# A change to a kernel

A Trainium2 kernel in Tile. Each change is traced through the code before it is run; then its result is given, and at the end why.

## The inputs

From the reference program:

~~~python
kernel_name = 'mk_decoder_postln_d2_seqx_r4_07ccd0'
~~~

The reference program's inputs, by name, type and shape:

~~~text
x: float32 [16, 128, 256]
ctx_1024: float32 [16, 128, 256]
mask_Bx1x1xS2_if1: int32 [16, 1, 1, 128]
L0_attn_c_attn_w: float32 [768, 256]
L0_attn_c_attn_b: float32 [768]
L0_attn_q2l_w: float32 [32, 16]
L0_attn_q2l_b: float32 [32]
L0_attn_kv2l_w: float32 [32, 16]
L0_attn_kv2l_b: float32 [32]
L0_attn_l2o_w: float32 [16, 32]
L0_attn_l2o_b: float32 [16]
L0_attn_wqk_w: float32 [32, 32]
L0_attn_wqk_b: float32 [32]
L0_attn_cproj_w: float32 [256, 256]
L0_attn_cproj_b: float32 [256]
L0_xattn_Wq: float32 [256, 256]
L0_xattn_bq: float32 [256]
L0_xattn_Wk: float32 [256, 256]
L0_xattn_bk: float32 [256]
L0_xattn_Wv: float32 [256, 256]
L0_xattn_bv: float32 [256]
L0_xattn_ln_gamma: float32 [256]
L0_xattn_ln_beta: float32 [256]
L0_ffn_w_gate: float32 [704, 256]
L0_ffn_w_up: float32 [704, 256]
L0_ffn_w_down: float32 [256, 704]
L1_attn_w_attn: float32 [512, 256]
L1_attn_b_attn: float32 [512]
L1_attn_w_k2: float32 [256, 256]
L1_attn_b_k2: float32 [256]
L1_attn_w_proj: float32 [256, 256]
L1_attn_b_proj: float32 [256]
L1_xattn_Wq: float32 [256, 256]
L1_xattn_bq: float32 [256]
L1_xattn_Wk: float32 [256, 256]
L1_xattn_bk: float32 [256]
L1_xattn_Wv: float32 [256, 256]
L1_xattn_bv: float32 [256]
L1_xattn_Wo: float32 [256, 256]
L1_xattn_bo: float32 [256]
L1_xattn_W1: float32 [256, 1024]
L1_xattn_b1: float32 [1024]
L1_xattn_W2: float32 [1024, 256]
L1_xattn_b2: float32 [256]
L1_xattn_g1: float32 [256]
L1_xattn_be1: float32 [256]
L1_xattn_g2: float32 [256]
L1_xattn_be2: float32 [256]
L1_ffn_weight: float32 [256, 256]
L1_ffn_bias: float32 [256]
~~~

## The kernel

This version passes the check below. Parts that the changes do not touch are left out, as marked.

~~~python
from contextlib import ExitStack
import concourse.bass as bass
import concourse.tile as tile
from concourse import mybir
from concourse.masks import make_causal_mask, make_identity
from concourse._compat import with_exitstack
F32 = mybir.dt.float32
BF16 = mybir.dt.bfloat16
I32 = mybir.dt.int32
U32 = mybir.dt.uint32
AF = mybir.ActivationFunctionType
ALU = mybir.AluOpType
AX = mybir.AxisListType
B, T, D, H, HD, LAT = 16, 128, 256, 16, 16, 32
P = 128
NS = 4
W3 = 3 * 4
VW = HD + 1
FF = 704
# ... lines 20 to 33 stand in the diff
        out[name] = slice(at, at + n)
        at += n
    return out, at
COL, NCOL = _places(COLS)
# ... lines 38 to 44 stand in the diff
    ("w_x0q", (P, 2, D)), ("w_x0kv", (P, 2, 2 * D)),
    ("w_gate", (P, NFC, D)), ("w_up", (P, NFC, D)), ("w_down", (P, 2, FF)),
    ("w_a1qk", (P, 2, 2 * 512)), ("w_a1k2", (P, 2, 512)), ("w_a1p", (P, 2, D)),
    ("w_x1q", (P, 2, 512)), ("w_x1k", (P, 2, 512)), ("w_x1v", (P, 2, H * VW)), ("w_x1o", (P, 2, D)),
    ("w_1", (P, 2, HID)), ("w_2", (P, 8, D)),
    ("w_f1", (P, 2, D)),
]
class Clock:
# ... lines 53 to 65 left out
    def run(self, eng, out, ins, cost, after=0.0):
        at = self.free[eng]
        k = self.key(out)
        for by, when in (self.wrote.get(k, (eng, 0.0)), self.read.get(k, (eng, 0.0))):
            at = max(at, when + 0.06 if by != eng else 0.0)
        for i in ins:
            by, when = self.wrote.get(self.key(i), (eng, 0.0))
            at = max(at, when + 0.06 if by != eng or eng == "GP" else 0.0)
# ... lines 74 to 79 left out
    def load(self, out, size, small=False):
        self.free["Q"] += size * P / (0.2e6 if not small else 0.1e6)
        self.wrote[self.key(out)] = ("Q", self.free["Q"])
# ... lines 83 to 89 left out
class Timed:
# ... lines 91 to 94 left out
    def fill(self, out, ins):
        bank = self._c.fresh.pop(Clock.key(out), None)
        if bank is None or self.filler is None:
            return
        lhsT, rhs = self.filler
        cost = 512 / 2400.0 * 1.04
        for _ in range(int(0.7 * self._c.wait(out, ins) / cost)):
            self._c.run("PE", bank, (), cost, 0.17)
            self._e.matmul(bank, lhsT=lhsT, rhs=rhs, start=True, stop=True)
    def _cost(self, op, out, ins, silu=False):
        n = max([_cols(out)] + [_cols(i) for i in ins])
        if self._n == "PE":
            lhsT, rhs = ins
            full = lhsT.dtype == F32
            cols = _cols(rhs)
# ... lines 110 to 151 left out
def decoder_kernel(ctx: ExitStack, tc: tile.TileContext, a: dict, out: bass.AP):
    nc = tc.nc
    clock = Clock()
    V, S, PE, GP = (
        Timed(clock, n, e) for n, e in (("V", nc.vector), ("S", nc.scalar), ("PE", nc.tensor), ("GP", nc.gpsimd))
    )
    const = ctx.enter_context(tc.tile_pool(name="const", bufs=1))
    own = ctx.enter_context(tc.tile_pool(name="own", bufs=1))
    wk = ctx.enter_context(tc.tile_pool(name="wk", bufs=2))
# ... lines 161 to 164 left out
    def load(name, queue, shape=None, src=None):
        w[name] = const.tile(list(shape or a[name].shape), F32, tag=name, name=name)
        queue.dma_start(out=w[name], in_=a[name] if src is None else src)
        clock.load(w[name], 4 * _cols(w[name]))
    def load_heads(name, at=0, n=H, queue=nc.sync):
        if name not in w:
            w[name] = const.tile([P, 2, a[name].shape[2] // 2], F32, tag=name, name=name)
        src = a[name][:, :, 32 * at : 32 * (at + n)].rearrange("p k (h d) -> p k h d", d=32)
        for kc in range(2):
            queue.dma_start(
                out=w[name][:, kc, HD * at : HD * (at + n)].rearrange("p (h d) -> p h d", d=HD),
                in_=src[:, kc, :, :HD],
            )
            clock.load(w[name], 4 * HD * n, True)
    incoming = {}
    def load_input(b):
        t = wk.tile([P, 2, P], F32, tag="xin", name=f"xT_in_{b}", bufs=3)
        nc.sync.dma_start(out=t, in_=a["xT"][:, :, b * T : (b + 1) * T])
        u = wk.tile([P, D], F32, tag="x0", name=f"x_in_{b}", bufs=3)
        nc.sync.dma_start(out=u, in_=a["x"][b])
        if b < NS:
            clock.load(t, 8 * P)
            clock.load(u, 4 * D)
        incoming[b] = (t, u)
    def raw(pool, tag, shape, src, queue, **kw):
        t = pool.tile(list(shape), F32, tag=tag, name=f"raw_{tag}", **kw)
# ... lines 191 to 196 stand in the diff
    for name in ("w_q2l", "w_q2l_p"):
        load(name, nc.scalar)
    for name in ("cosT", "sinT"):
        load(name, nc.sync)
    raw_v = raw(wk, "e", (P, 2, D), a["w_qkv"][:, :, 2 * D :], nc.scalar, bufs=8)
    raw_l2o = raw(own, "D0", (P, 4 * VW), a["w_l2o"], nc.sync)
    for name in ("w_kv2l", "w_kv2l_p", "w_wqk"):
        load(name, nc.sync)
    rows = const.tile([P, NROW], F32, tag="rows", name="rows")
    nc.gpsimd.dma_start(out=rows, in_=a["rows"].partition_broadcast(P))
    clock.load(rows, 4 * NROW)
    load_input(1)
# ... lines 209 to 219 stand in the diff
    load("w_cproj", nc.sync)
    for name in ("w_x0kv", "w_x0q", "blk"):
        load(name, nc.sync)
    cols = w["cols"]
    def col(name, i=0):
        s = COL[name].start + i
        return cols[:, s : s + 1]
    def row(name):
        return rows[:, ROW[name]]
    ident = const.tile([P, P], F32, tag="ident", name="ident")
# ... lines 230 to 234 left out
    GP.memset(cm, 0.0)
    nc.gpsimd.affine_select(
        out=cm, in_=cm, compare_op=ALU.is_ge, fill=-1e30, base=0, pattern=[[-1, P]], channel_multiplier=1
    )
    GP.tensor_copy(causal, cm)
    strict = const.tile([P, P], F32, tag="strict", name="strict")
    GP.memset(strict, 1.0)
    nc.gpsimd.affine_select(
        out=strict, in_=strict, compare_op=ALU.is_gt, fill=0.0, base=0, pattern=[[1, P]], channel_multiplier=-1
# ... lines 244 to 270 stand in the diff
            parity[:, o : o + 1], ident.rearrange("p (g o d) -> p o g d", o=2, d=HD)[:, o], AX.XY, ALU.add
        )
    GP.tensor_scalar(parity_half, parity, 0.5, None, ALU.mult)
    ones3 = const.tile([P, P], BF16, tag="ones3", name="ones3")
    GP.memset(ones3, 1.0)
# ... lines 276 to 287 stand in the diff
        return turns[name] % n
    rings = {}
    def ring(pool, tag, bufs, shape, dtype, name):
        t = pool.tile(shape, dtype, tag=tag, name=name, bufs=bufs)
        held = rings.setdefault(tag, [])
        if len(held) >= bufs:
            old = min(held, key=clock.done)
            held.remove(old)
            clock.read[Clock.key(t)] = ("", clock.done(old))
        held.append(t)
        return t
    def psum(pool, tag, shape, name, dtype=F32):
        t = ring(pool, tag, 4, [P, 512], F32, "ps_" + name)
        clock.fresh[Clock.key(t)] = t[:, :]
# ... lines 302 to 307 left out
        if len(shape) == 2:
            v = v.rearrange("p (a b) -> p a b", b=shape[1])
        elif len(shape) == 3:
            v = v.rearrange("p (a b c) -> p a b c", b=shape[1], c=shape[2])
        return v
    def bank(shape, name, dtype=F32):
        return psum(ps_p, "p", shape, name, dtype)
    def work(tag, bufs, shape, name, dtype=F32):
        return ring(wk, tag, bufs, shape, dtype, name)
    def mine(s, tag, shape, name, dtype=F32):
# ... lines 318 to 323 stand in the diff
        mv = small(2, "bnmv", f"mv_{name}")
        V.bn_aggr(mv, st)
        ve = small(1, "ve", f"ve_{name}")
        GP.tensor_scalar(ve, mv[:, 1:2], EPS, None, ALU.add)
        r = small(1, "rstd", f"rstd_{name}")
        GP.tensor_tensor(r, ve, half, ALU.pow)
        return mv[:, 0:1], r
    def layernorm(dst, h, name):
# ... lines 332 to 335 left out
        S.activation(dst, h, AF.Identity, bias=mr, scale=r)
# ... lines 337 to 341 left out
    xs = {}
    def new_x(b, s, name):
        k = turn(f"x{s}", 2)
        return mine(s, f"x{k}_", [P, D], f"x_{name}_{b}")
    def transposed(src, n_chunks, dst, name):
        for c0 in range(0, n_chunks, 4):
            n = min(4, n_chunks - c0)
            t = bank((n, P), f"tr_{name}_{c0}")
# ... lines 350 to 372 stand in the diff
        def begin(ss, transposed_):
            for r in range(4):
                if masked is None:
                    PE.matmul(
                        ss[r], lhsT=ident_b, rhs=causal.unsqueeze(1).to_broadcast([P, 4, P]), start=True, stop=False
                    )
# ... lines 379 to 395 left out
        left = [small(16, "left", f"left{i}_{name}").rearrange("p (r c) -> p r c", c=4) for i in range(2)]
# ... lines 397 to 420 left out
        for r in range(4):
            e.append(work("e", 8, [P, 4, P], f"e_{name}_{r}"))
            S.activation(e[r], st[r], AF.Exp)
            if masked is None:
                GP.affine_select(
                    out=e[r], in_=e[r], compare_op=ALU.is_ge, fill=0.0, base=0, pattern=[[0, 4], [1, P]],
                    channel_multiplier=-1,
# ... lines 428 to 442 left out
        for c in range(4):
            PE.transpose(t[:, c * P : (c + 1) * P], ys[:, c, :], ident)
        no = 2 if pairs else 1
        t = t.rearrange("p (o n d) -> p o n d", o=no, d=32)
        ri = small(16, "ri", f"ri_{name}").rearrange("p (o n d) -> p o n d", o=no, d=1)
        V.reciprocal(ri, t[:, :, :, HD : HD + 1])
        y = mine(s, "y", [P, D], f"y_{name}")
        V.tensor_tensor(
            y.rearrange("p (n o d) -> p o n d", o=no, d=HD), t[:, :, :, :HD],
# ... lines 452 to 458 stand in the diff
    def features(y, s, name):
        yield "PE", "p", y
# ... lines 461 to 471 stand in the diff
    def to_grid(dst, src, n, size, top, least, magic, low, name):
        width = n * size
        s3 = src.rearrange("p (n s) -> p n s", s=size)
        am, sc, rc = (small(n, k, f"{k}_{name}", 2) for k in ("am", "sc", "rc"))
        V.tensor_reduce(am, s3, AX.X, ALU.max, apply_absolute_value=True)
        V.tensor_scalar(sc, am, 1.0 / top, least, ALU.mult, ALU.max)
        V.reciprocal(rc, sc)
# ... lines 479 to 487 left out
        if low is None:
            ab = work("ft", 1, [P, width], f"ft_{name}")
            S.activation(ab, xn, AF.Abs)
            V.scalar_tensor_tensor(xn, ab, -(2.0**-23), xn, ALU.mult, ALU.add)
        V.tensor_tensor(xn, xn, st, ALU.add)
        V.tensor_tensor(xn, xn, st, ALU.subtract)
        V.tensor_tensor(
            dst.rearrange("p (n s) -> p n s", s=size), x3, sc.unsqueeze(2).to_broadcast([P, n, size]), ALU.mult
        )
    def fp4(dst, src, width, name):
        to_grid(dst, src, width // 16, 16, 6.0, 1e-12, 1.5 * 2.0**22, 1.0 - 2.0**-23, name)
# ... lines 499 to 505 stand in the diff
        for kc in range(2):
            for oc in range(2):
                PE.transpose(t[:, 2 * kc + oc, :], raw_v[:, kc, oc * P : (oc + 1) * P], ident)
        vT = work("e", 8, [P, 4, P], "fold_vT")
        S.copy(vT, t)
        yield "PE", "p"
        t = bank((P,), "fold_k")
        PE.transpose(t, w["w_kv2l"], ident)
# ... lines 514 to 517 left out
        PE.matmul(p, lhsT=kT, rhs=raw_l2o, start=True, stop=True)
# ... lines 519 to 523 left out
        for kc in range(2):
            p = bank((H * VW,), f"fold_w{kc}")
            for oc in range(2):
                PE.matmul(
                    p[:, oc * 8 * VW : (oc + 1) * 8 * VW], lhsT=vT[:, 2 * kc + oc, :], rhs=m, start=True, stop=True
                )
            S.copy(wv[:, kc, :], p)
# ... lines 531 to 537 stand in the diff
                at = (2 * oc + i) * 4 * VW
                PE.matmul(
# ... lines 540 to 562 stand in the diff
        return v
    def l0_attn(b, s):
# ... lines 565 to 574 stand in the diff
        k = mine(s, "C", [P, 4, P], f"k0_{b}")
        rot = mine(s, "D", [P, 4, P], f"rot_{b}")
        for what, at, dst in (("q2l", 0, rot), ("kv2l", 2, k)):
            yield "PE", "p2", qk
            ps = [bank((4, P), f"lat{i}_{what}_{b}") for i in range(2)]
            for i in range(2):
# ... lines 581 to 588 left out
            for half_ in range(2):
                for i, (bias, tab) in enumerate(((what, cos), (what + "_p", sin))):
                    V.scalar_tensor_tensor(
                        ro[i][:, half_::2, :], ps[half_][:, i::2, :], col(bias), tab, ALU.add, ALU.mult
                    )
            GP.tensor_tensor(dst, ro[0], ro[1], ALU.add)
        yield "PE", "p", rot
        p = bank((4, P), f"qfk_{b}")
        PE.matmul(p, lhsT=w["w_wqk"], rhs=rot, start=True, stop=True)
# ... lines 598 to 613 stand in the diff
        t = mine(s, "ctx", [P, 2, P], f"ctx_{name}_{b}")
        nc.sync.dma_start(out=t, in_=a["ctxT"][:, :, b * T : (b + 1) * T])
        clock.wrote[clock.key(t)] = ("Q", max(clock.free["PE"], clock.free["Q"]) + 2.5)
        return t
# ... lines 618 to 627 stand in the diff
        for c in range(2):
            PE.matmul(
                p2[:, c, :], lhsT=kv[:, c * P : (c + 1) * P], rhs=kv[:, D + c * P : D + (c + 1) * P],
                start=True, stop=True,
            )
# ... lines 633 to 642 stand in the diff
            PE.matmul(p3[:, c, :], lhsT=qT[:, c, :], rhs=bd[:, c, :], start=True, stop=True)
# ... lines 644 to 650 stand in the diff
    gu = const.tile([P, 2, 2, FF], F32, tag="gu", name="gu")
    down = const.tile([P, NFC, D], F32, tag="down", name="qw_down")
    wf = const.tile([P, 2, D], F32, tag="qw_f1", name="qw_f1")
    def quantised_weights():
        yield ("V",)
        downs = []
        for which, name in enumerate(("w_gate", "w_up")):
            for t, i, j in raws[name]:
# ... lines 659 to 661 left out
                p = bank((4, P), f"wt_{name}_{j}")
                for jj in range(2):
                    for kc in range(2):
                        PE.transpose(p[:, 2 * kc + jj, :], q[:, jj * D + kc * P : jj * D + (kc + 1) * P], ident)
                n = min(2 * P, FF - j * P)
                for kc in range(2):
                    S.copy(
                        gu[:, which, kc, j * P : j * P + n],
# ... lines 670 to 690 stand in the diff
        for j in range(2):
            q = work("t2", 3, [P, D], f"raw_f1_{j}")
            nc.sync.dma_start(out=q, in_=a["w_f1"][:, j, :])
            yield ("V",)
            fp6(q, q, D, f"wf1_{j}")
            yield "PE", "p"
            transposed(q, 2, wf[:, :, j * P : (j + 1) * P], f"wf1_{j}")
    def l0_ffn(b, s):
# ... lines 699 to 701 left out
        qT = yield from features(q, s, f"xq_{b}")
        h = mine(s, "A", [P, FF], f"hh_{b}")
        w2 = FF // 2
        for j in range(2):
            cs = slice(j * w2, (j + 1) * w2)
            yield "PE", "p2", qT
            pg, pu = (bank((w2,), f"{n}_{b}_{j}") for n in ("pg", "pu"))
            for which, p in enumerate((pg, pu)):
                for kc in range(2):
                    PE.matmul(p, lhsT=qT[:, kc, :], rhs=gu[:, which, kc, cs], start=(kc == 0), stop=(kc == 1))
            si = work("silu", 1, [P, w2], f"silu_{b}_{j}")
            S.activation(si, pg, AF.Silu)
            V.tensor_tensor(h[:, cs], si, pu, ALU.mult)
# ... lines 715 to 741 stand in the diff
        qa = mine(s, "A", [P, 2, P], f"a1qa_{b}")
# ... lines 743 to 758 stand in the diff
                ALU.mult, ALU.add,
            )
        v = values(s, f"a1_{b}")
# ... lines 762 to 768 stand in the diff
        V.tensor_tensor(
            er[: P - 1, :, 0:4:3, :], ahead[: P - 1, :].rearrange("p (n o d) -> p n o d", o=2, d=HD),
            y[: P - 1, :].rearrange("p (n o d) -> p n o d", o=2, d=HD), ALU.subtract,
        )
        ss = quad(f"ma_{b}")
        rs = [slice(32 * r, 32 * r + 32) for r in range(4)]
# ... lines 775 to 778 left out
        for r in range(4):
# ... lines 780 to 782 left out
            else:
                S.copy(m[r], ss[r])
                GP.affine_select(
                    out=m[r], in_=m[r], compare_op=ALU.is_gt, fill=0.0, base=0, pattern=[[0, 4], [1, P]],
                    channel_multiplier=-1,
# ... lines 788 to 790 left out
        for i in range(2):
# ... lines 792 to 794 left out
                        p[32 * j : 32 * j + 32, i, :],
                        lhsT=er[: P - 1, 4 * i + j, 2 * o : 2 * o + 2, :].rearrange("p o d -> p (o d)"),
                        rhs=m[j][: P - 1, 2 * o + i, :], start=(o == 0), stop=False,
                    )
            PE.matmul(p[:, i, :], lhsT=y[:, i * P : (i + 1) * P], rhs=ident, start=False, stop=True)
        release("e", m)
# ... lines 801 to 807 stand in the diff
        mi = work("mi", 2, [P, P], f"mi_{b}", I32)
        nc.sync.dma_start(out=mi, in_=a["mask"][:, b * T : (b + 1) * T].partition_broadcast(P))
        q = mine(s, "B", [P, 2, P], f"x1q_{b}")
        k = mine(s, "C", [P, 4, P], f"x1k_{b}")
        yield "PE", "p", ctx_
        mb = work("mb", 2, [P, P], f"mb_{b}")
        V.tensor_scalar(mb, mi, 0.0, None, ALU.not_equal)
# ... lines 815 to 840 stand in the diff
        for i in range(2):
# ... lines 842 to 856 stand in the diff
        yield from layernorm_affine(z, h, "g2", xb, f"x1j_{b}")
        xs[b] = new_x(b, s, "x1")
# ... lines 859 to 869 stand in the diff
    def stages(b, s):
        ctx_ = context(b, s, "")
        yield from l0_attn(b, s)
        yield from l0_xattn(b, s, ctx_)
        yield from l0_ffn(b, s)
        yield from l1_attn(b, s)
        yield from l1_xattn(b, s, ctx_)
        yield from l1_ffn(b, s)
# ... lines 878 to 881 left out
    def release(name, tiles):
        if name == "place":
            name = f"place{NS - 1}"
        at = max(clock.done(t) for t in tiles)
        free[name].extend([at] * (B if name in ("gu", "wv") else 1))
    class Run:
        def __init__(self, age, gen, need):
            self.age, self.gen, self.need, self.ready = age, gen, need, 0.0
        def start(self):
            at = clock.free[self.need[0]]
            tiles = [clock.wrote.get(clock.key(n), ("", 0.0))[1] + 0.06 for n in self.need[1:] if not isinstance(n, str)]
            at = max([at] + (tiles or [self.ready]))
            for n in self.need[1:]:
                if not isinstance(n, str):
                    continue
                if n == "quad" or n[0] == "p" and n in ("p", "p2"):
                    held = sorted(clock.done(t) for t in rings.get("s" if n == "quad" else "p", []))
                    k = 4 if n == "quad" else int(n[1:] or 1)
                    if len(held) == 4:
                        at = max(at, held[k - 1])
                elif not free[n]:
                    return None
                else:
                    at = max(at, min(free[n]))
            return at
        def step(self):
            for n in self.need[1:]:
                if isinstance(n, str) and n in free:
                    free[n].remove(min(free[n]))
            clock.last = 0.0
            self.need = next(self.gen, None)
            self.ready = clock.last
# ... lines 914 to 920 stand in the diff
        for name in ("w_x1q", "w_x1k"):
            load_heads(name)
        for name in ("w_x1v", "w_x1o", "w_1", "w_2"):
            load(name, nc.sync)
        runs = [Run(-1, fold_values(), ("PE",)), Run(0.5, quantised_weights(), ("V",))]
        runs += [Run(b, stages(b, b % NS), ("PE", f"place{b % NS}")) for b in range(B)]
        while runs:
            able = [(r.start(), r.age, r) for r in runs]
            able = [r for r in able if r[0] is not None]
            first = min(r[0] for r in able)
# ... lines 931 to 934 left out
def _arrays(i):
# ... lines 936 to 939 left out
    def heads32(m):
        o = np.zeros((H, 32) + m.shape[1:], f)
        o[:, :HD] = m.reshape((H, HD) + m.shape[1:])
        return o.reshape((512,) + m.shape[1:])
# ... lines 944 to 949 left out
    def ones17(m, one):
        o = np.full(m.shape[:-1] + (H, VW), one, f)
        o[..., :HD] = m.reshape(m.shape[:-1] + (H, HD))
        return o.reshape(m.shape[:-1] + (H * VW,))
    swap = np.arange(LAT) ^ 1
    L0 = {k[8:]: v for k, v in i.items() if k.startswith("L0_attn_")}
    X0 = {k[9:]: v for k, v in i.items() if k.startswith("L0_xattn_")}
    A1 = {k[8:]: v for k, v in i.items() if k.startswith("L1_attn_")}
    X1 = {k[9:]: v for k, v in i.items() if k.startswith("L1_xattn_")}
    inv = (f(1.0) / f(10000.0) ** (np.arange(0, LAT, 2, dtype=f) / f(LAT))).astype(f)
    ang = np.repeat(np.outer(np.arange(T, dtype=f), inv).astype(f), 2, axis=-1)
    sign = np.where(np.arange(LAT) % 2 == 0, f(-1), f(1))
# ... lines 962 to 987 stand in the diff
        return split(o)
    l2o = np.zeros((LAT, VW), f)
    l2o[:, :HD] = L0["l2o_w"].T
    wa = A1["w_attn"]
    out = {
        "xT": split(i["x"].reshape(-1, D).T), "x": i["x"], "ctxT": split(i["ctx_1024"].reshape(-1, D).T),
# ... lines 994 to 1000 stand in the diff
        "w_wqk": diag(L0["wqk_w"].T, 4), "w_l2o": diag(l2o, 4), "w_cproj": split(L0["cproj_w"].T),
        "w_x0q": split(X0["Wq"].T), "w_x0kv": split(np.concatenate([X0["Wk"], X0["Wv"]], 0).T),
        "w_gate": pad(i["L0_ffn_w_gate"]), "w_up": pad(i["L0_ffn_w_up"]), "w_down": split(i["L0_ffn_w_down"]),
        "w_a1qk": split(np.concatenate([heads32(wa[:D]), heads32(wa[D:])], 0).T),
        "w_a1k2": split(heads32(A1["w_k2"]).T), "w_a1p": split(A1["w_proj"].T),
        "w_x1q": split(heads32(X1["Wq"].T).T), "w_x1k": split(heads32(X1["Wk"].T).T),
        "w_x1v": split(ones17(X1["Wv"], 0.0)), "w_x1o": split(X1["Wo"]),
        "w_1": split(X1["W1"]), "w_2": split(X1["W2"]),
# ... lines 1009 to 1020 left out
    for name, shape in ARRAYS:
# ... lines 1022 to 1030 left out
~~~

## The check

Each version is built for the chip and then run in the instruction-level simulator with its race detector on. The run must end, and the outputs must be finite and agree with the reference within bounds. A version can fail by a data race, a semaphore race, a deadlock, NaN or inf, wrong values, a read of memory that it has not written, or a refusal by the build. The simulator fills memory that was never written with NaN and refuses most reads of bytes that still belong to an earlier tile. Tile gives a tile its slot at its first write; tiles of one tag take their slots in the order in which the code first writes them, while other ready work may be reordered; a deadlock over slots is found when the kernel is built.

## Change 1, to the kernel above

~~~diff
--- before.py
+++ after.py
@@ -20,14 +20,16 @@
 NFC = 6
 HID = 1024
 EPS = 1e-5
-COLS = [
-    ("qkv", 6), ("q2l", 1), ("q2l_p", 1), ("kv2l", 1), ("kv2l_p", 1), ("wqk", 1),
-    ("x0q", 2), ("a1q", 4), ("a1k", 4), ("a1k2", 4), ("x1q", 4), ("x1k", 4), ("b1", 8), ("sel", 1),
+COLS = [("v", 2), ("q2l", 1), ("q2l_p", 1), ("kv2l", 1), ("kv2l_p", 1), ("wqk", 1)]
+ROWS = [("l2o", H * VW), ("x0g", D), ("x0b", D), ("g1", D), ("be1", D), ("g2", D), ("be2", D)]
+BIASES = [
+    ("qkv", 0, 0, 512), ("x0kv", 1, P, 512), ("x1v", 0, P, H * VW), ("cproj", 2, P, D), ("a1p", 2, P + D, D),
+    ("x1o", 3, P, D), ("x1b2", 3, P + D, D), ("f1", 0, P + H * VW, D),
+    ("x0q", 0, 656, 256), ("a1q", 2, 656, 256), ("a1k", 0, 784, 256), ("a1k2", 2, 784, 256),
+    ("x1q", 0, 912, 256), ("x1k", 2, 912, 256), ("b1", 0, 1040, 512), ("b1", 0, 1168, 512),
 ]
-ROWS = [
-    ("l2o", H * VW), ("cproj", D), ("x0kv", 2 * D), ("x0g", D), ("x0b", D), ("a1p", D),
-    ("x1v", H * VW), ("x1o", D), ("x1b2", D), ("g1", D), ("be1", D), ("g2", D), ("be2", D), ("f1", D),
-]
+SPREAD = ("qkv", "x0q", "a1q", "a1k", "a1k2", "x1q", "x1k", "b1")
+NB = 1296
 def _places(parts):
     at, out = 0, {}
     for name, n in parts:
@@ -38,7 +40,7 @@
 ROW, NROW = _places(ROWS)
 ARRAYS = [
     ("xT", (P, 2, B * T)), ("x", (B, T, D)), ("ctxT", (P, 2, B * T)), ("mask", (1, B * T)),
-    ("cols", (P, NCOL)), ("rows", (1, NROW)),
+    ("cols", (P, NCOL)), ("rows", (1, NROW)), ("biases", (4, NB)),
     ("cosT", (P, T)), ("sinT", (P, T)), ("blk", (P, P)),
     ("w_qkv", (P, 2, 3 * D)), ("w_q2l", (P, P)), ("w_q2l_p", (P, P)), ("w_kv2l", (P, P)), ("w_kv2l_p", (P, P)),
     ("w_wqk", (P, P)), ("w_l2o", (P, 4 * VW)), ("w_cproj", (P, 2, D)),
@@ -191,6 +193,18 @@
         queue.dma_start(out=t, in_=src)
         clock.load(t, 4 * _cols(t))
         return t
+    braw = []
+    for i, queue in ((1, nc.scalar), (2, nc.gpsimd)):
+        n = (656, NB - 656)[i - 1]
+        t = own.tile([P, n], F32, tag=f"A{i}", name=f"braw{i}")
+        GP.memset(t, 0.0)
+        for g in range(4):
+            queue.dma_start(
+                out=t[32 * g : 32 * g + 3, :],
+                in_=a["biases"][g : g + 1, 656 * (i - 1) : 656 * (i - 1) + n].partition_broadcast(3),
+            )
+        clock.load(t, 4 * n * 12 // P, True)
+        braw.append(t)
     load("w_qkv", nc.sync, (P, 2, 2 * D), a["w_qkv"][:, :, : 2 * D])
     load("cols", nc.scalar)
     load_input(0)
@@ -209,11 +223,12 @@
     load_input(2)
     raws = {"w_gate": [], "w_up": []}
     for name, at, tag, n in (
-        ("w_gate", 0, "A", 4), ("w_gate", 4, "B", 2), ("w_up", 0, "C", 2), ("w_up", 2, "D", 2), ("w_up", 4, "y", 2)
+        ("w_gate", 0, "e", 2), ("w_gate", 2, "A", 2), ("w_gate", 4, "B", 2),
+        ("w_up", 0, "C", 2), ("w_up", 2, "D", 2), ("w_up", 4, "t2", 2),
     ):
         src = a[name][:, at : at + n, :]
-        if tag == "y":
-            t = raw(wk, "t2", (P, n, D), src, nc.sync, bufs=3)
+        if tag in ("e", "t2"):
+            t = raw(wk, tag, (P, n, D), src, nc.sync, bufs=8 if tag == "e" else 3)
         else:
             t = raw(own, f"{tag}{NS - 1}", (P, n, D), src, nc.sync)
         raws[name] += [(t, i, at + i) for i in range(0, n, 2)]
@@ -244,27 +259,22 @@
     )
     half = const.tile([P, 1], F32, tag="half", name="half")
     GP.memset(half, -0.5)
+    unit = const.tile([P, 32], F32, tag="unit", name="unit")
+    V.tensor_reduce(unit, ident.rearrange("p (r i) -> p i r", i=32), AX.X, ALU.add)
     pick = const.tile([P, 4], BF16, tag="pick", name="pick")
-    GP.memset(pick, 0.0)
-    for r in range(4):
-        for i in range(3):
-            nc.gpsimd.affine_select(
-                out=pick, in_=pick, compare_op=ALU.not_equal, fill=1.0, base=-32 * r - 4 * i, pattern=[[-1, 4]],
-                channel_multiplier=1,
-            )
+    pick_f = const.tile([P, 4], F32, tag="pick_f", name="pick_f")
+    V.tensor_reduce(pick_f, unit[:, :W3].rearrange("p (i c) -> p c i", c=4), AX.X, ALU.add)
+    V.tensor_copy(pick, pick_f)
+    group = const.tile([P, 4], F32, tag="group", name="group")
+    V.tensor_reduce(group, ident.rearrange("p (g i) -> p g i", i=32)[:, :, :3], AX.X, ALU.add)
+    sel = const.tile([P, 4, P], BF16, tag="sel", name="sel")
+    V.tensor_copy(sel, group.unsqueeze(2).to_broadcast([P, 4, P]))
     maxima = [const.tile([P, 4, 32], BF16, tag=f"maxima{i}", name=f"maxima{i}") for i in range(2)]
     for t in maxima:
         GP.memset(t, 0.0)
     errors = [const.tile([P, 8, 4, HD], F32, tag=f"errors{i}", name=f"errors{i}") for i in range(2)]
     for t in errors:
         GP.memset(t, 0.0)
-    dense = [const.tile([P, P], F32, tag=f"dense{o}", name=f"dense{o}") for o in range(2)]
-    for o, t in enumerate(dense):
-        GP.memset(t, 0.0)
-        GP.tensor_copy(
-            t[:, 64 * o : 64 * o + 64].rearrange("p (r d) -> p r d", d=HD),
-            ident.rearrange("p (r d) -> p r d", d=32)[:, :, :HD],
-        )
     parity, parity_half = (const.tile([P, 2], F32, tag=n, name=n) for n in ("parity", "parity_half"))
     for o in range(2):
         V.tensor_reduce(
@@ -276,12 +286,8 @@
     PE.filler = (ident_b, ones3.unsqueeze(1).to_broadcast([P, 4, P]))
     terms = const.tile([P, 1], F32, tag="terms", name="terms")
     GP.memset(terms, 0.0)
-    for r in range(4):
-        for i, term in enumerate((-998244352.0, -1753088.0, -2560.0)):
-            nc.gpsimd.affine_select(
-                out=terms, in_=terms, compare_op=ALU.not_equal, fill=term, base=-32 * r - i, pattern=[[0, 1]],
-                channel_multiplier=1,
-            )
+    for i, term in enumerate((-998244352.0, -1753088.0, -2560.0)):
+        V.scalar_tensor_tensor(terms, unit[:, i : i + 1], term, terms, ALU.mult, ALU.add)
     turns = {}
     def turn(name, n):
         turns[name] = turns.get(name, -1) + 1
@@ -318,6 +324,37 @@
         return ring(own, f"{tag}{s}", 1, shape, dtype, name)
     def small(n, tag, name, bufs=4):
         return ring(sm, tag, bufs, [P, n], F32, name)
+    later = const.tile([P, 2], F32, tag="later", name="later")
+    V.tensor_scalar(later[:, 0:1], unit[:, 0:1], 1.0, None, ALU.subtract)
+    V.tensor_tensor(later[:, 1:2], later[:, 0:1], unit[:, 1:2], ALU.add)
+    def three_terms(dst, src, n):
+        left = src
+        for i in range(2):
+            t = work("silu", 1, [P, n], "term", BF16)
+            S.copy(t, left)
+            to = dst if i == 1 else work("fC", 1, [P, n], "left")
+            V.scalar_tensor_tensor(to, t, later[:, i : i + 1], left, ALU.mult, ALU.add)
+            left = to
+    bt = const.tile([P, NB], BF16, tag="bt", name="bt")
+    three_terms(bt[:, :656], braw[0], 656)
+    three_terms(bt[:, 656:], braw[1], NB - 656)
+    place = {}
+    for name, g, c, n in BIASES:
+        place.setdefault(name, []).append((g, c, n))
+    g, c, n = place["a1p"][0]
+    GP.tensor_scalar(bt[32 * g : 32 * g + 32, c : c + n], bt[32 * g : 32 * g + 32, c : c + n], 2.0, None, ALU.mult)
+    bl = const.tile([P, H * VW], BF16, tag="bl", name="bl")
+    def bias_row(p, name, waits=()):
+        PE.fill(p, waits)
+        if name == "l2o":
+            g, src = 0, bl
+        else:
+            g, c, n = place[name][0]
+            src = bt[:, c : c + n]
+        PE.matmul(p, lhsT=sel[:, g, :], rhs=src, start=True, stop=False)
+    def bias_chunk(p, name, i):
+        g, c, _ = place[name][i // 4]
+        PE.matmul(p, lhsT=bt[:, c : c + P], rhs=sel[:, g + i % 4, :], start=True, stop=False)
     def moments(h, name):
         st = small(6, "bnst", f"st_{name}")
         V.bn_stats(st, h)
@@ -350,23 +387,31 @@
             for i in range(n):
                 PE.transpose(t[:, i, :], src[:, (c0 + i) * P : (c0 + i + 1) * P], ident)
             S.copy(dst[:, c0 : c0 + n, :], t)
-    def project(p, stationary, rhs):
+    def project(p, weight, rhs, *biases):
+        PE.fill(p, [rhs])
+        n = p.shape[1] // len(biases)
+        for c in range(p.shape[1]):
+            name, first = biases[c // n]
+            bias_chunk(p[:, c, :], name, first + c % n)
         for c in range(p.shape[1]):
             for kc in range(2):
-                PE.matmul(p[:, c, :], lhsT=stationary(c, kc), rhs=rhs[:, kc, :], start=(kc == 0), stop=(kc == 1))
+                PE.matmul(
+                    p[:, c, :], lhsT=weight[:, kc, c * P : (c + 1) * P], rhs=rhs[:, kc, :], start=False, stop=(kc == 1)
+                )
+    def product(p, lhsT, weight, name):
+        bias_row(p, name, [lhsT])
+        n = lhsT.shape[1]
+        for c in range(n):
+            PE.matmul(p, lhsT=lhsT[:, c, :], rhs=weight[:, c, :], start=False, stop=(c == n - 1))
     def by_groups(ss, lhsT, rhs, start, stop):
         for c in range(4):
             for r in range(4):
                 PE.matmul(ss[r][:, c, :], lhsT=lhsT(r, c), rhs=rhs(r, c), start=start, stop=stop and c == 3)
     def quad(name):
         return [psum(ps_s, "s", (4, P), f"{name}_{r}") for r in range(4)]
-    def by_parity(dst, p, bias):
+    def by_parity(dst, p):
         for o in range(2):
-            for j in range(2):
-                S.activation(
-                    dst[:, 2 * o + j, :], p[:, j, :], AF.Identity, bias=bias[:, 2 * o + j : 2 * o + j + 1],
-                    scale=parity[:, o : o + 1],
-                )
+            S.activation(dst[:, 2 * o : 2 * o + 2, :], p, AF.Identity, scale=parity[:, o : o + 1])
     def attention(b, s, q, k, v, masked, name):
         nq = q.shape[1]
         pairs = nq == 2
@@ -452,7 +497,7 @@
             ri.to_broadcast([P, no, 16 // no, HD]), ALU.mult,
         )
         return y
-    def with_bias(b, s, name, tag="z"):
+    def with_bias(b, s, name, tag):
         t = mine(s, tag, [P, D], f"xb_{name}_{b}")
         GP.tensor_tensor(t, xs[b], row(name), ALU.add)
         return t
@@ -461,11 +506,10 @@
         yT = mine(s, "yT", [P, 2, P], f"yT_{name}")
         transposed(y, 2, yT, name)
         return yT
-    def out_proj(yT, weight, residual, s, name):
+    def out_proj(yT, weight, bias, residual, s, name):
         yield "PE", "p", yT
         p = bank((D,), f"op_{name}")
-        for c in range(2):
-            PE.matmul(p, lhsT=yT[:, c, :], rhs=weight[:, c, :], start=(c == 0), stop=(c == 1))
+        product(p, yT, weight, bias)
         h = mine(s, "yT", [P, D], f"h_{name}")
         V.tensor_tensor(h, p, residual, ALU.add)
         return h
@@ -499,7 +543,6 @@
     def fp6(dst, src, width, name):
         to_grid(dst, src, width // 32, 32, 7.5, 1e-30, 1.5 * 2.0**20, None, name)
     wv = const.tile([P, 2, H * VW], F32, tag="wv", name="wv")
-    hb = {}
     def fold_values():
         yield "PE", "p"
         t = bank((4, P), "fold_t")
@@ -531,7 +574,7 @@
         p = bank((H * VW,), "fold_b")
         for oc in range(2):
             PE.matmul(
-                p[:, oc * 8 * VW : (oc + 1) * 8 * VW], lhsT=col("qkv", 4 + oc).to_broadcast([P, P]), rhs=m,
+                p[:, oc * 8 * VW : (oc + 1) * 8 * VW], lhsT=col("v", oc).to_broadcast([P, P]), rhs=m,
                 start=True, stop=False,
             )
             for i in range(2):
@@ -540,23 +583,8 @@
                     p[:, at : at + 4 * VW], lhsT=col("kv2l").to_broadcast([P, P]), rhs=raw_l2o, start=False, stop=(i == 1)
                 )
         V.tensor_tensor(row("l2o"), p, row("l2o"), ALU.add)
-        release("wv", [rows, wv])
-        yield "PE", "p"
-        p = bank((10,), "biases")
-        at = COL["a1q"].start
-        for o in range(2):
-            PE.matmul(p, lhsT=dense[o], rhs=cols[:, at + o : at + 20 : 2], start=(o == 0), stop=(o == 1))
-        bias = const.tile([P, 10], F32, tag="biases", name="biases")
-        S.copy(bias, p)
-        for name, i, f in (("a1q", 0, HD**-0.5), ("a1k2", 4, HD**-0.5 * 0.01), ("x1q", 6, HD**-0.5)):
-            hb[name] = const.tile([P, 2], F32, tag="b_" + name, name="b_" + name)
-            GP.tensor_scalar(hb[name], bias[:, i : i + 2], f, None, ALU.mult)
-        for name, i in (("a1k", 2), ("x1k", 8)):
-            hb[name] = const.tile([P, 4], F32, tag="b_" + name, name="b_" + name)
-            GP.tensor_tensor(
-                hb[name].rearrange("p (o j) -> p o j", o=2), bias[:, i : i + 2].unsqueeze(1).to_broadcast([P, 2, 2]),
-                parity.unsqueeze(2).to_broadcast([P, 2, 2]), ALU.mult,
-            )
+        three_terms(bl, row("l2o"), H * VW)
+        release("wv", [bl, wv])
     def values(s, name):
         v = mine(s, "v", [P, H * VW + HD], f"v_{name}")
         GP.memset(v[:, H * VW :], 0.0)
@@ -565,10 +593,9 @@
         xT, xs[b] = incoming[b]
         yield "PE", "p", xT
         p = bank((4, P), f"qk_{b}")
-        project(p, lambda c, kc: w["w_qkv"][:, kc, c * P : (c + 1) * P], xT)
+        project(p, w["w_qkv"], xT, ("qkv", 0))
         qk = mine(s, "A", [P, 4, P], f"qk_{b}")
-        for c in range(4):
-            S.activation(qk[:, c, :], p[:, c, :], AF.Identity, bias=col("qkv", c))
+        S.copy(qk, p)
         cos = w["cosT"].unsqueeze(1).to_broadcast([P, 2, P])
         sin = w["sinT"].unsqueeze(1).to_broadcast([P, 2, P])
         q = mine(s, "B", [P, 4, P], f"q0_{b}")
@@ -598,16 +625,14 @@
         S.activation(q, p, AF.Identity, bias=wqk_b, scale=LAT**-0.5)
         yield "PE", "p", "wv", xT
         p = bank((H * VW,), f"v0_{b}")
-        for kc in range(2):
-            PE.matmul(p, lhsT=xT[:, kc, :], rhs=wv[:, kc, :], start=(kc == 0), stop=(kc == 1))
+        product(p, xT, wv, "l2o")
         v = values(s, f"a0_{b}")
-        V.tensor_tensor(v[:, : H * VW], p, row("l2o"), ALU.add)
-        xb = with_bias(b, s, "cproj")
+        S.copy(v[:, : H * VW], p)
         if b + 3 < B:
             load_input(b + 3)
         y = yield from attention(b, s, q, k, v, None, f"a0_{b}")
         yT = yield from features(y, s, f"a0_{b}")
-        h = yield from out_proj(yT, w["w_cproj"], xb, s, f"a0_{b}")
+        h = yield from out_proj(yT, w["w_cproj"], "cproj", xs[b], s, f"a0_{b}")
         xs[b] = new_x(b, s, "a0")
         yield from layernorm(xs[b], h, f"a0_{b}")
     def context(b, s, name):
@@ -618,10 +643,9 @@
     def l0_xattn(b, s, ctx_):
         yield "PE", "p", ctx_
         p = bank((2 * D,), f"x0kv_{b}")
-        for kc in range(2):
-            PE.matmul(p, lhsT=ctx_[:, kc, :], rhs=w["w_x0kv"][:, kc, :], start=(kc == 0), stop=(kc == 1))
+        product(p, ctx_, w["w_x0kv"], "x0kv")
         kv = mine(s, "A", [P, 2 * D], f"kv_{b}")
-        V.tensor_tensor(kv, p, row("x0kv"), ALU.add)
+        S.copy(kv, p)
         xT = yield from features(xs[b], s, f"x0_{b}")
         yield "PE", "p", kv, xT
         p2 = bank((2, P), f"x0m_{b}")
@@ -633,10 +657,9 @@
         bd = work("bd", 1, [P, 2, P], f"bd_{b}")
         V.tensor_tensor(bd, p2, w["blk"].unsqueeze(1).to_broadcast([P, 2, P]), ALU.mult)
         p = bank((2, P), f"x0q_{b}")
-        project(p, lambda c, kc: w["w_x0q"][:, kc, c * P : (c + 1) * P], xT)
-        qT = mine(s, "z", [P, 2, P], f"x0q_{b}")
-        for c in range(2):
-            S.activation(qT[:, c, :], p[:, c, :], AF.Identity, bias=col("x0q", c))
+        project(p, w["w_x0q"], xT, ("x0q", 0))
+        qT = mine(s, "B", [P, 2, P], f"x0q_{b}")
+        S.copy(qT, p)
         yield "PE", "p", bd, qT
         p3 = bank((2, P), f"x0a_{b}")
         for c in range(2):
@@ -644,7 +667,7 @@
         h = mine(s, "yT", [P, D], f"h_x0_{b}")
         V.tensor_tensor(h, p3.rearrange("p a b -> p (a b)"), xs[b], ALU.add)
         xb = with_bias(b, s, "x0b", "y")
-        z = mine(s, "z", [P, D], f"z_x0_{b}")
+        z = mine(s, "C", [P, D], f"z_x0_{b}")
         yield from layernorm_affine(z, h, "x0g", xb, f"x0i_{b}")
         xs[b] = new_x(b, s, "x0")
         yield from layernorm(xs[b], z, f"x0_{b}")
@@ -670,21 +693,22 @@
                         p[:, 2 * kc : 2 * kc + 2, :].rearrange("p j n -> p (j n)")[:, :n],
                     )
                 yield ("V",)
-            downs.append(mine(NS - 1, "AD"[which], [P, FF], f"raw_down_{which}"))
-            nc.sync.dma_start(out=downs[which], in_=a["w_down"][:, which, :])
-        for j, q in enumerate(downs):
-            fp4(q, q, FF, f"down_{j}")
-            for f0 in (0, 4):
-                yield "PE", "p"
-                t = bank((4, P), f"wt_down_{j}_{f0}")
-                for f in range(f0, min(f0 + 4, NFC)):
-                    n = min(P, FF - f * P)
-                    PE.transpose(t[:n, f - f0, :], q[:, f * P : f * P + n], ident)
-                if f0 == 0:
-                    S.copy(down[:, 0:4, j * P : (j + 1) * P], t)
-                else:
-                    S.copy(down[:, 4, j * P : (j + 1) * P], t[:, 0, :])
-                    S.copy(down[:64, 5, j * P : (j + 1) * P], t[:64, 1, :])
+            for at, n in ((0, 384), (384, 320)):
+                q = mine(NS - 1, "ABCD"[len(downs)], [P, n], f"raw_down_{which}_{at}")
+                nc.sync.dma_start(out=q, in_=a["w_down"][:, which, at : at + n])
+                downs.append((which, at // P, n, q))
+        for j, f0, n, q in downs:
+            fp4(q, q, n, f"down_{j}_{f0}")
+            yield "PE", "p"
+            t = bank((3, P), f"wt_down_{j}_{f0}")
+            for f in range(3):
+                m = min(P, n - f * P)
+                PE.transpose(t[:m, f, :], q[:, f * P : f * P + m], ident)
+            if f0 == 0:
+                S.copy(down[:, 0:3, j * P : (j + 1) * P], t)
+            else:
+                S.copy(down[:, 3:5, j * P : (j + 1) * P], t[:, 0:2, :])
+                S.copy(down[:64, 5, j * P : (j + 1) * P], t[:64, 2, :])
             yield ("V",)
         release("gu", [gu, down])
         release("place", [gu])
@@ -715,27 +739,25 @@
         yield "V", h
         fp4(h, h, FF, f"h_{b}")
         yield "PE", "p2", h
-        hT = mine(s, "D", [P, NFC, P], f"hT_{b}")
-        transposed(h, 4, hT, f"hq_{b}")
+        hT = [mine(s, "B", [P, 4, P], f"hT0_{b}"), mine(s, "C", [P, 2, P], f"hT1_{b}")]
+        transposed(h, 4, hT[0], f"hq_{b}")
         t = bank((2, P), f"tr_hq_{b}_5")
         for f in (4, 5):
             n = min(P, FF - f * P)
             PE.transpose(t[:n, f - 4, :], h[:, f * P : f * P + n], ident)
-        S.copy(hT[:, 4, :], t[:, 0, :])
-        S.copy(hT[:64, 5, :], t[:64, 1, :])
-        yield "PE", "p", hT
+        S.copy(hT[1][:, 0, :], t[:, 0, :])
+        S.copy(hT[1][:64, 1, :], t[:64, 1, :])
+        yield "PE", "p", *hT
         p = bank((D,), f"dn_{b}")
         for f in range(NFC):
             n = min(P, FF - f * P)
-            PE.matmul(p, lhsT=hT[:n, f, :], rhs=down[:n, f, :], start=(f == 0), stop=(f == NFC - 1))
+            PE.matmul(p, lhsT=hT[f // 4][:n, f % 4, :], rhs=down[:n, f, :], start=(f == 0), stop=(f == NFC - 1))
         r = mine(s, "yT", [P, D], f"h_f0_{b}")
         V.tensor_tensor(r, p, xs[b], ALU.add)
         xs[b] = new_x(b, s, "f0")
         yield from layernorm(xs[b], r, f"f0_{b}")
     def l1_attn(b, s):
         xT = yield from features(xs[b], s, f"x1a_{b}")
-        ahead = mine(s, "ahead", [P, D], f"ahead_{b}")
-        nc.sync.dma_start(out=ahead[: P - 1, :], in_=xs[b][1:P, :])
         sc = HD**-0.5
         q = mine(s, "B", [P, 2, P], f"a1q_{b}")
         k = mine(s, "C", [P, 4, P], f"a1k_{b}")
@@ -743,16 +765,14 @@
         ka = mine(s, "D", [P, 4, P], f"a1ka_{b}")
         yield "PE", "p", xT
         p = bank((4, P), f"a1qk_{b}")
-        project(p, lambda c, kc: w["w_a1qk"][:, kc, c * P : (c + 1) * P], xT)
-        for j in range(2):
-            S.activation(q[:, j, :], p[:, j, :], AF.Identity, bias=hb["a1q"][:, j : j + 1], scale=sc)
+        project(p, w["w_a1qk"], xT, ("a1q", 0), ("a1k", 0))
+        S.activation(q, p[:, 0:2, :], AF.Identity, scale=sc)
         V.scalar_tensor_tensor(qa, q, 0.02, q, ALU.mult, ALU.min)
-        by_parity(k, p[:, 2:4, :], hb["a1k"])
+        by_parity(k, p[:, 2:4, :])
         yield "PE", "p", xT
         p = bank((2, P), f"a1k2_{b}")
-        project(p, lambda c, kc: w["w_a1k2"][:, kc, c * P : (c + 1) * P], xT)
-        for j in range(2):
-            S.activation(ka[:, 2 + j, :], p[:, j, :], AF.Tanh, bias=hb["a1k2"][:, j : j + 1], scale=sc * 0.01)
+        project(p, w["w_a1k2"], xT, ("a1k2", 0))
+        S.activation(ka[:, 2:4, :], p, AF.Tanh, scale=sc * 0.01)
         for o in range(2):
             GP.tensor_scalar(
                 ka[:, 2 * o : 2 * o + 2, :], ka[:, 2:4, :], parity_half[:, o : o + 1], parity_half[:, o : o + 1],
@@ -762,7 +782,8 @@
         v3 = v[:, : H * VW].rearrange("p (h d) -> p h d", d=VW)
         GP.memset(v3[:, :, HD : HD + 1], 1.0)
         GP.tensor_copy(v3[:, :, :HD], xs[b].rearrange("p (h d) -> p h d", d=HD))
-        xb = with_bias(b, s, "a1p")
+        ahead = mine(s, "yT", [P, D], f"ahead_{b}")
+        nc.sync.dma_start(out=ahead[: P - 1, :], in_=xs[b][1:P, :])
         y = yield from attention(b, s, q, k, v, None, f"a1_{b}")
         yield "PE", "quad", "e", "err", ka, qa
         er = errors[turn("errors", 2)]
@@ -801,7 +822,7 @@
         release("err", [er])
         yT = mine(s, "yT", [P, 2, P], f"yT_a1_{b}")
         S.copy(yT, p)
-        h = yield from out_proj(yT, w["w_a1p"], xb, s, f"a1_{b}")
+        h = yield from out_proj(yT, w["w_a1p"], "a1p", xs[b], s, f"a1_{b}")
         xs[b] = new_x(b, s, "a1")
         yield from layernorm(xs[b], h, f"a1_{b}")
     def l1_xattn(b, s, ctx_):
@@ -815,26 +836,23 @@
         mr = mine(s, "mr", [P, P], f"mr_{b}", BF16)
         V.tensor_scalar(mr, mi, 0.0, terms, ALU.is_equal, ALU.mult)
         p = bank((2, P), f"x1k_{b}")
-        project(p, lambda c, kc: w["w_x1k"][:, kc, c * P : (c + 1) * P], ctx_)
-        by_parity(k, p, hb["x1k"])
+        project(p, w["w_x1k"], ctx_, ("x1k", 0))
+        by_parity(k, p)
         GP.tensor_tensor(k, k, mb.unsqueeze(1).to_broadcast([P, 4, P]), ALU.mult)
         yield "PE", "p", ctx_
         p = bank((H * VW,), f"x1v_{b}")
-        for kc in range(2):
-            PE.matmul(p, lhsT=ctx_[:, kc, :], rhs=w["w_x1v"][:, kc, :], start=(kc == 0), stop=(kc == 1))
+        product(p, ctx_, w["w_x1v"], "x1v")
         v = values(s, f"x1_{b}")
-        V.tensor_tensor(v[:, : H * VW], p, row("x1v"), ALU.add)
-        xb = with_bias(b, s, "x1o")
+        S.copy(v[:, : H * VW], p)
         xT = yield from features(xs[b], s, f"x1_{b}")
         yield "PE", "p", xT
         p = bank((2, P), f"x1q_{b}")
-        project(p, lambda c, kc: w["w_x1q"][:, kc, c * P : (c + 1) * P], xT)
-        for j in range(2):
-            S.activation(q[:, j, :], p[:, j, :], AF.Identity, bias=hb["x1q"][:, j : j + 1], scale=HD**-0.5)
+        project(p, w["w_x1q"], xT, ("x1q", 0))
+        S.activation(q, p, AF.Identity, scale=HD**-0.5)
         y = yield from attention(b, s, q, k, v, mr, f"x1_{b}")
         yT = yield from features(y, s, f"x1y_{b}")
-        h = yield from out_proj(yT, w["w_x1o"], xb, s, f"x1_{b}")
-        t = mine(s, "z", [P, D], f"x1_{b}")
+        h = yield from out_proj(yT, w["w_x1o"], "x1o", xs[b], s, f"x1_{b}")
+        t = mine(s, "C", [P, D], f"x1_{b}")
         yield from layernorm_affine(t, h, "g1", row("be1"), f"x1i_{b}")
         tT = yield from features(t, s, f"x1t_{b}")
         ff = []
@@ -842,15 +860,14 @@
             yield "PE", "p", tT
             ff.append(mine(s, "AD"[i], [P, 4, P], f"ff{i}_{b}"))
             p = bank((4, P), f"ff_{b}_{i}")
-            project(p, lambda c, kc: w["w_1"][:, kc, (4 * i + c) * P : (4 * i + c + 1) * P], tT)
-            for c in range(4):
-                S.activation(ff[i][:, c, :], p[:, c, :], AF.Relu, bias=col("b1", 4 * i + c))
-        GP.tensor_tensor(t, t, row("x1b2"), ALU.add)
+            project(p, w["w_1"][:, :, 4 * i * P : 4 * (i + 1) * P], tT, ("b1", 4 * i))
+            S.activation(ff[i], p, AF.Relu)
         xb = with_bias(b, s, "be2", "B")
         yield "PE", "p", *ff
         p = bank((D,), f"ff2_{b}")
+        bias_row(p, "x1b2", ff)
         for c in range(8):
-            PE.matmul(p, lhsT=ff[c // 4][:, c % 4, :], rhs=w["w_2"][:, c, :], start=(c == 0), stop=(c == 7))
+            PE.matmul(p, lhsT=ff[c // 4][:, c % 4, :], rhs=w["w_2"][:, c, :], start=False, stop=(c == 7))
         h = mine(s, "yT", [P, D], f"h_ff_{b}")
         V.tensor_tensor(h, p, t, ALU.add)
         z = mine(s, "y", [P, D], f"z_x1_{b}")
@@ -859,11 +876,10 @@
         yield from layernorm(xs[b], z, f"x1_{b}")
     def l1_ffn(b, s):
         yield "V", xs[b]
-        xb = with_bias(b, s, "f1")
         q = mine(s, "y", [P, D], f"f1q_{b}")
         fp6(q, xs[b], D, f"f1_{b}")
         qT = yield from features(q, s, f"f1_{b}")
-        h = yield from out_proj(qT, wf, xb, s, f"f1_{b}")
+        h = yield from out_proj(qT, wf, "f1", xs[b], s, f"f1_{b}")
         y = mine(s, "y", [P, D], f"out_{b}")
         yield from layernorm(y, h, f"f1_{b}")
         nc.sync.dma_start(out=out[b], in_=y)
@@ -914,7 +930,6 @@
     with tc.manual_schedule(engines={PE.engine, V.engine, S.engine, GP.engine, nc.sync.engine}):
         wqk_b = const.tile([P, 1], F32, tag="wqk_b", name="wqk_b")
         GP.tensor_scalar(wqk_b, col("wqk"), LAT**-0.5, None, ALU.mult)
-        GP.tensor_tensor(row("a1p"), row("a1p"), row("a1p"), ALU.add)
         for name, at in (("w_a1qk", 0), ("w_a1qk", H), ("w_a1k2", 0)):
             load_heads(name, at)
         load("w_a1p", nc.sync)
@@ -962,26 +977,28 @@
     cosT = np.tile(np.cos(ang).T, (4, 1)).astype(f)
     sinT = np.tile((np.sin(ang) * sign).T, (4, 1)).astype(f)
     blk = np.kron(np.eye(8, dtype=f), np.full((HD, HD), HD**-0.5, f))
-    sel = np.zeros((P, 1), f)
-    sel[HD::32] = 1.0
-    x1q = heads32(X1["bq"]).reshape(4, P).T.copy()
-    x1q[HD::32] = HD**0.5
     cols = {
-        "qkv": L0["c_attn_b"].reshape(6, P).T,
+        "v": L0["c_attn_b"][2 * D :].reshape(2, P).T,
         "q2l": np.tile(L0["q2l_b"], 4)[:, None], "q2l_p": np.tile(L0["q2l_b"][swap], 4)[:, None],
         "kv2l": np.tile(L0["kv2l_b"], 4)[:, None], "kv2l_p": np.tile(L0["kv2l_b"][swap], 4)[:, None],
         "wqk": np.tile(L0["wqk_b"], 4)[:, None],
-        "x0q": X0["bq"].reshape(2, P).T,
-        "a1q": heads32(A1["b_attn"][:D]).reshape(4, P).T, "a1k": heads32(A1["b_attn"][D:]).reshape(4, P).T,
-        "a1k2": heads32(A1["b_k2"]).reshape(4, P).T,
-        "x1q": x1q, "x1k": heads32(X1["bk"]).reshape(4, P).T, "b1": X1["b1"].reshape(8, P).T, "sel": sel,
     }
     rows = {
-        "l2o": ones17(np.tile(L0["l2o_b"], H), 1.0), "cproj": L0["cproj_b"],
-        "x0kv": np.concatenate([X0["bk"], X0["bv"]]), "x0g": X0["ln_gamma"], "x0b": X0["ln_beta"],
-        "a1p": A1["b_proj"], "x1v": ones17(X1["bv"], 1.0), "x1o": X1["bo"], "x1b2": X1["b2"],
-        "g1": X1["g1"], "be1": X1["be1"], "g2": X1["g2"], "be2": X1["be2"], "f1": i["L1_ffn_bias"],
+        "l2o": ones17(np.tile(L0["l2o_b"], H), 1.0), "x0g": X0["ln_gamma"], "x0b": X0["ln_beta"],
+        "g1": X1["g1"], "be1": X1["be1"], "g2": X1["g2"], "be2": X1["be2"],
     }
+    added = {
+        "qkv": [L0["c_attn_b"][: 2 * D]], "x0q": [X0["bq"]], "a1q": [A1["b_attn"][:D]], "a1k": [A1["b_attn"][D:]],
+        "a1k2": [A1["b_k2"]], "x1q": [X1["bq"]], "x1k": [X1["bk"]], "b1": [X1["b1"][:512], X1["b1"][512:]],
+        "x0kv": [np.concatenate([X0["bk"], X0["bv"]])], "x1v": [ones17(X1["bv"], 1.0)], "cproj": [L0["cproj_b"]],
+        "a1p": [A1["b_proj"]], "x1o": [X1["bo"]], "x1b2": [X1["b2"]], "f1": [i["L1_ffn_bias"]],
+    }
+    biases = np.zeros((4, NB), f)
+    for name, g, c, n in BIASES:
+        m = added[name].pop(0)
+        m = m.reshape(-1, P) if name in SPREAD else m[None, :]
+        for k, r in enumerate(m):
+            biases[g + k, c : c + len(r)] = r
     def pad(m):
         o = np.zeros((NFC * P, m.shape[1]), f)
         o[:FF] = m
@@ -994,7 +1011,7 @@
         "mask": i["mask_Bx1x1xS2_if1"].reshape(1, -1),
         "cols": np.concatenate([cols[n] for n, _ in COLS], 1),
         "rows": np.concatenate([rows[n] for n, _ in ROWS])[None, :],
-        "cosT": cosT, "sinT": sinT, "blk": blk,
+        "biases": biases, "cosT": cosT, "sinT": sinT, "blk": blk,
         "w_qkv": split(L0["c_attn_w"].T),
         "w_q2l": diag(L0["q2l_w"].T, 4, 2), "w_q2l_p": diag(L0["q2l_w"][swap].T, 4, 2),
         "w_kv2l": diag(L0["kv2l_w"].T, 4, 2), "w_kv2l_p": diag(L0["kv2l_w"][swap].T, 4, 2),
~~~

### Trace

1. The diff, hunk by hunk.
 - `COLS`, `ROWS`, `BIASES`, `NB`: most biases move into a `(4, 1296)` array, `biases`.
 - `braw`: two `own` tiles, tags `A1` and `A2`, [P,656] and [P,640], zeroed and then filled on 3 rows in each 32.
 - `raws`: the first gate pair goes to tag `e`, the last up pair to `t2`.
 - `unit`, `pick`, `group`, `sel`, `terms` are made from VectorE reductions; `dense` goes.
 - `three_terms`, `bt`, `bl`, `bias_row`, `bias_chunk`: biases become bf16 matmuls that open a PSUM group.
 - `project`, `out_proj`, `by_parity` are rewritten, `product` is added; `hb` goes.
 - The layer functions call these; tags `z` and `ahead` give way to `B`, `C`, `yT`; `hT` is split in two.
 - `w_down` is quantised in pieces of 384 and 320. The host builds `biases`.

2. Layout of `BIASES`. Columns 0:128 hold `qkv` on groups 0 to 3. In 128:656, group 0 has `x1v` 128:400 and `f1` 400:656; group 1 has `x0kv` 128:640; group 2 has `cproj` 128:384 and `a1p` 384:640; group 3 has `x1o` and `x1b2`. From 656: `x0q` g0,1 with `a1q` g2,3; at 784 `a1k` with `a1k2`; at 912 `x1q` with `x1k`; at 1040 and 1168 the two halves of `b1`. The last ends at 1296 = `NB`. Nothing overlaps, and `added[name].pop(0)` pops `b1` twice from a list of two.

3. Are all rows of `braw` written? `GP.memset(t, 0.0)` covers the tile, and the DMAs then write `t[32 * g : 32 * g + 3, :]`. Tile orders the overlapping writes. [P,656] fits the `A` slot of [P,704]. Closed by the memset.

4. The masks. `unit[p,i]` is 1 where p%32 == i. `pick_f[p,c]` sums `unit` at c, 4+c, 8+c, as the old selects on `-32 * r - 4 * i` did. `group[p,g]` is 1 on p = 32g..32g+2. `terms` gets its three values at p%32 = 0, 1, 2. The reductions write F32, and bf16 comes from a copy. `pick` and `terms` equal the old contents.

5. `three_terms`. `later[:,0]` is 0 at p%32 = 0 and -1 elsewhere; `later[:,1]` is 0 at 0 and 1, -1 elsewhere. Trip 0 leaves x on row 0 and x - bf16(x) on the others. Trip 1 keeps rows 0 and 1 and subtracts once more on row 2. Stored as bf16, the three rows sum to x. Tags `silu` and `fC` have one slot each; every earlier holder has its last reader before the next first write. For `bl`, `sel[:,0,:]` picks rows 0 to 2 only. Doubling `bt[64:96, 384:640]` replaces the removed doubling of `row("a1p")`.

6. `product`. `bias_row` issues one matmul with `start=True` over the whole width of `p`; the two weight matmuls follow with `start=False` on the same columns. The bits of all columns used are set, so both add. `ff2` works alike with 8 trips. Correct.

7. `project` for `qk_0`: `p` is `bank((4, P))`, 512 fp32 columns, exactly one 2 KiB bank. The first loop issues, for c = 0, 1, 2, 3, `PE.matmul(p, lhsT=bt[:, c : c + P], rhs=sel[:, g + i % 4, :], start=True, stop=False)` on `p[:, c, :]`. Only afterwards does the second loop issue the weight matmuls, all `start=False`. Do the bits for chunk 0 survive until its weights arrive?
 The Trainium skill's PSUM page says a `first_mm` matmul clears the written bits of the whole 2 KiB bank over the quadrants it writes, leaving the data, and that a matmul without the flag overwrites where the bit is clear.
 - c=0 start: bits of columns 0:128 set.
 - c=1 start: the whole bank cleared, 128:256 set.
 - c=2 start: cleared, 256:384 set.
 - c=3 start: cleared, only 384:512 set.
 - weights c=0, kc=0: bits clear, so the bias is overwritten; kc=1 adds. Chunk 0 is W·x without bias.
 - weights c=1 and c=2: the same.
 - weights c=3: bits set, bias kept.
 So the biases of chunks 0 to 2 are lost. TensorE matmuls complete in program order, as the same page states, so every schedule gives this.

8. Does something before it rescue the bits? `PE.fill(p, [rhs])` may write the whole bank with `start=True, stop=True`, but it precedes the bias matmuls, whose starts clear its bits. The old `project` finished both `kc` trips of chunk c before chunk c+1 started, so a later start cleared only bits no longer needed. The new order separates start from accumulation.

9. Which values lose their bias? `qk`: all of q (chunks 0, 1) and half of k (chunk 2). `x0q`: chunk 0 of 2. `a1qk`: both a1q chunks and a1k chunk 0. `a1k2`, `x1k`, `x1q`: chunk 0. `ff`: b1 chunks 0 to 2 and 4 to 6. These values are finite, since overwriting stores real products.

10. Does the loss matter to the check? `added` fills them from `c_attn_b`, `bq`, `b1` and so on, from the drawn inputs. Their magnitudes are not printed; if all were zero, the loss would change no value. Six of eight `b1` chunks, before a Relu, feed the output through `w_2`; nonzero biases there would show.

11. The rest of `project`: with `("a1q", 0), ("a1k", 0)`, n = 2, and c = 2 takes `a1k` chunk 0. For `b1` at 4, `place[name][1]` with i%4 = 0. Indices are right. The scales also agree: `scale=sc` on (p + b) equals the old bias times `HD**-0.5`.

12. Tags. `ahead` takes `yT` after the last reader of `xT`, the `a1k2` projection, and is read before `yT_a1` is written. `hT[1][:64, 1, :]` is read as `[:n]` with n = 64 for f = 5. Pieces `A3`, `B3` are rewritten after the w_gate raws are consumed, and `C3`, `D3` after those of w_up. With n = 320, the third transpose has m = 64, matching `down[:64, 5]`. These close.

13. Tag `e` holds `raw_v` and a gate raw among 8 slots. The gate raw is the first one read by `quantised_weights`, which needs only `("V",)`. The token counts of `free["e"]` are left out, so this stays a small doubt about slots.

14. Weighing: the bank-wide clear in `project` is certain on every schedule and, on the chip, silent. No race, unwritten read or illegal operand was found. The forecast is wrong values; the doubt is the size of the drawn biases.

Verdict before the run: it gives wrong values (chance of passing: 17 in 100).

### Result

The version deadlocked.

~~~text
DeadlockException: Deadlock detected!
Tile x_in_8_4038 (needed by I-4039, InstDMACopy from kernel.py::186) is waiting for a slot of tag 'x0' of pool 'wk' (bufs=3); all of that tag's slots are held by x_in_5_699, x_in_6_1520, x_in_7_3806.
If the tiles on a line above must be live at the same time, raise bufs= for their tag or give some of them another tag.
  line 1044, in kernel: with _tile.TileContext(nc) as tc:
~~~

## Trying a fix

The message says x_in_8_4038 waits for one of the 3 slots of tag x0, held by x_in_5, x_in_6 and x_in_7. `load_input(b + 3)` at b = 5 writes x_in_8. Before the change, `with_bias(b, s, "cproj")` was the last reader of x_in_5 and stood above that load. The change passes `xs[b]` to `out_proj` as residual, so x_in_5 is read after attention, behind the load. Sync also carries the later `ctx`, `mask` and `ahead` copies of other runs; likely one that must run first queues behind the blocked load. A repair can end the input's life before the load. A copy into the place's x tile does so without moving loads that later runs index in `incoming`. Step 7's fault in `project` is mended too.

~~~diff
--- before.py
+++ after.py
@@ -394,5 +394,4 @@
             name, first = biases[c // n]
             bias_chunk(p[:, c, :], name, first + c % n)
-        for c in range(p.shape[1]):
             for kc in range(2):
                 PE.matmul(
@@ -629,4 +628,7 @@
         v = values(s, f"a0_{b}")
         S.copy(v[:, : H * VW], p)
+        x_in = xs[b]
+        xs[b] = new_x(b, s, "in")
+        GP.tensor_copy(xs[b], x_in)
         if b + 3 < B:
             load_input(b + 3)
~~~

With the copy, each x_in tile has its last reader before the load that needs its slot, as before the change. The copy takes one of the two existing x tiles of its place, whose readers from the previous run precede it, so no space is added. In `project` each bias start is followed by its own weight matmuls before the next start clears the bank. The remaining risk is a hidden slot order among `yT`, `B` and `C`, or a value fault; both look less likely than a pass. Chance of passing: 77 in 100.

The patched version passed the check.

The run confirms that the deadlock is gone and the values agree; the patched version was not run on a chip. The patch cures the fault. It gives up only the direct residual read, at the price of one GpSimd copy per input; raising `bufs` for `x0` is another place to mend, untried here. Neither hunk was tested alone, so the `project` hunk is not proven needed. That other copies queue behind the load rests partly on left-out lines.

## Why change 1 failed

A slot is free for its next tile only after the last read of the tile in it, and the check's text gives a tile its slot at its first write. Before the change, the last read of each input stood above `load_input(b + 3)` in the code of the same run, so the load never waited for anything behind itself. `tc.manual_schedule` lists `nc.sync.engine`, which issues the load, so likely the later sync DMAs keep their place behind it. The message prints the stuck DMA and the holders, not the rest of the cycle.

On a chip. The build stops while the instructions are being ordered, so no program exists and nothing reaches a chip.

The trace in hindsight. Step 12, headed "Tags", is where the miss lies, though what it says of the tags it names holds: it followed `ahead`, `hT` and the `w_down` pieces, and step 13 took `e`, but no step visited `x0`. Step 6 judged `product` and never asked what passing `xs[b]` as the residual does to the lifetime of that tile. No step mentions the dropped `with_bias(b, s, "cproj")`.

The printed code shows what was missed: `bufs=3` on `x0`, the load above `attention`, and the residual read inside `out_proj`. In code order four inputs, b to b+3, overlap on three slots.

Step 14 ranked the PSUM clear first as certain; a build that stops comes before any values. Step 7 itself agrees with the Trainium skill's PSUM page: a later `start=True` clears the bank's bits. That wrong-values outcome was not run. The patched version does not meet it, because in its `project` the weight matmuls of each chunk follow that chunk's bias before the next start.

To carry over. When a change moves the last read of a loaded tile to a later place, find that tile's new last reader and check whether the prefetch that reuses its slot now comes before it, counting live tiles against `bufs`.
